# A change to a kernel

A Trainium2 kernel in raw Bass. Each change is traced through the code before it is run; then its result is given, and at the end why.

## The inputs

From the reference program:

~~~python
kernel_name = 'mk_metaformer_d1_conv_nhwc128_2ec4f1'
~~~

The reference program's inputs, by name, type and shape:

~~~text
x: float32 [4, 32, 128, 128]
L0_conv_key_w: float32 [1, 16, 16, 9, 2]
L0_conv_key_skip_w: float32 [1, 16]
L0_conv_key_skip_b: float32 [16]
L0_conv_query_w: float32 [1, 16, 16, 9, 2]
L0_conv_query_skip_w: float32 [1, 16]
L0_conv_query_skip_b: float32 [16]
L0_conv_value_w: float32 [1, 16, 16, 9, 2]
L0_conv_value_skip_w: float32 [1, 16]
L0_conv_value_skip_b: float32 [16]
L0_conv_proj_w: float32 [16, 1, 32, 17, 2]
L0_conv_proj_skip_w: float32 [16, 1]
L0_conv_proj_skip_b: float32 [1]
L0_conv_norm1_g: float32 [1]
L0_conv_norm1_b: float32 [1]
L0_conv_attn_norm_g: float32 [1]
L0_conv_attn_norm_b: float32 [1]
L0_conv_norm2_g: float32 [1]
L0_conv_norm2_b: float32 [1]
L0_conv_mixer_w1: float32 [1, 1, 32, 17, 2]
L0_conv_mixer_skip_w1: float32 [1, 1]
L0_conv_mixer_skip_b1: float32 [1]
L0_conv_mixer_norm_g1: float32 [1]
L0_conv_mixer_norm_b1: float32 [1]
L0_conv_mixer_w2: float32 [1, 1, 32, 17, 2]
L0_conv_mixer_skip_w2: float32 [1, 1]
L0_conv_mixer_skip_b2: float32 [1]
L0_conv_mixer_norm_g2: float32 [1]
L0_conv_mixer_norm_b2: float32 [1]
L0_conv_mixer_out_g: float32 [1]
L0_conv_mixer_out_b: float32 [1]
L0_ffn_W: float32 [128, 128]
L0_ffn_V: float32 [128, 128]
L0_ffn_gamma: float32 [128]
L0_ffn_beta: float32 [128]
~~~

## The kernel

This version passes the check below. Parts that the changes do not touch are left out, as marked.

~~~python
from contextlib import ExitStack
import numpy as np
import concourse.bass as bass
from concourse import mybir
F32 = mybir.dt.float32
I32 = mybir.dt.int32
ALU = mybir.AluOpType
ACT = mybir.ActivationFunctionType
AX = mybir.AxisListType
NT, H, W = 128, 128, 128
NB, TB = 4, 32
NH, HG = 16, 4
MH, MW = 32, 16
MODES = MW * 2 * MH
LH, LW = 16, 8
NF = 65
PIX = H * W
# ... lines 18 to 28 stand in the diff
MIX_ACT = 4
LAG_LN, LAG_TR, LAG_MV, LAG_W, LAG_WX, LAG_BN = 6, 7, 8, 9, 10, 12
STEPS, BURN = 16, 8
GUESS = 0.5
Q = H // STEPS
CHUNKS = TB * Q
# ... lines 35 to 42 stand in the diff
ROW_AT = {n: (i, 1) for i, n in enumerate(SCALARS)}
for _i, _n in enumerate(["query_skip_w", "key_skip_w", "value_skip_w", "proj_skip_w"]):
    ROW_AT[_n] = (len(SCALARS) + NH * _i, NH)
# ... lines 46 to 49 left out
def constants():
    n = np.arange(128)
    def func(f, k):
# ... lines 53 to 75 stand in the diff
    basis17 = np.concatenate([cw, sw[:, 1:]], 1) / 128
    fr = np.zeros((128, 128))
    fr[:64] = np.concatenate([ch.T, -sh.T], 0)
    block = np.zeros((128, 512))
    for j in range(4):
        block[32 * j:32 * j + 16, 128 * j:128 * j + 128] = 2 * cw.T[1:17]
# ... lines 82 to 88 stand in the diff
        x += p.shape[1]
    return np.concatenate(out, 1).astype(np.float32), at
CONST, CONST_AT = constants()
def metaformer(nc, t, out):
    x_tok = t["x"].rearrange("b s h w -> (b s) h w")
    x_row = t["x"].rearrange("b s h w -> h (b s) w")
    out_row = out.rearrange("b s h w -> h (b s) w")
    ctx = ExitStack()
    with ctx:
# ... lines 98 to 101 left out
        PS = ctx.enter_context(nc.psum_tensor("PS", [128, 8, 512], F32))
        CST = sb("CST", [128, CONST.shape[1]])
        def const(name):
# ... lines 105 to 116 stand in the diff
        BIG3 = sb("BIG3", [128, PIX])
        SML = sb("SML", [128, 2624])
# ... lines 119 to 124 left out
            v = a.rearrange(" ".join(names) + " -> (" + " ".join(names) + ")") if len(names) > 1 else a
            return v.unsqueeze(0)
# ... lines 127 to 143 stand in the diff
        w_key = wcp[:, 1376:1664].rearrange("n (h w v) -> n h w v", h=LH, v=2)
        w_qry = wcp[:, 1664:1952].rearrange("n (h w v) -> n h w v", h=LH, v=2)
        wy = BIG3[0:NH, 10276:11812].rearrange("n (w k h) -> n w k h", k=3, h=MH)
        wtmp = BIG3[0:NH, 15824:16336].rearrange("n (w h) -> n w h", h=MH)
# ... lines 148 to 164 stand in the diff
        prob = BIG3[:, 512:1024].rearrange("t (n s) -> t n s", s=TB)
        stmp = BIG3[:, 1024:1536].rearrange("t (n s) -> t n s", s=TB)
        g_s = BIG3[:, 1536:1664]
        cbd = BIG3[:, 1664:1792]
# ... lines 169 to 172 left out
        smax = BIG3[:, 2112:2128]
        ssum = BIG3[:, 2128:2144]
# ... lines 175 to 181 stand in the diff
        x_mix = BIG3[:, 5632:5632 + 512 * MIX_RING].rearrange("t (k w h) -> t k w h", k=MIX_RING, h=H)
        zt = BIG3[0:64, 0:4096].rearrange("k (t p) -> k t p", p=32)
        ta1 = BIG3[:, 4096:8192].rearrange("k (g n) -> k g n", n=H)
# ... lines 185 to 201 left out
        ts = BIG3[:, 10336:11872].rearrange("t (w k h) -> t w k h", k=3, h=MH)
# ... lines 203 to 207 left out
        ln_r = SML[:, 1024:1152]
        ln_b = SML[:, 1152:1280]
        w_t = SML[:, 1280:1408]
        v_t = SML[:, 1408:1536]
# ... lines 212 to 222 left out
        def s(name):
            if name not in scn:
                scn[name] = len(scn)
                assert len(scn) <= 54
            return sc[:, scn[name]:scn[name] + 1]
        def prm(name):
            a, n = ROW_AT[name]
            return PRM[:, a:a + n]
        def modes(a):
            return a.rearrange("t (w v h) -> t w v h", v=2, h=MH)
# ... lines 233 to 238 stand in the diff
                sems[name] = sem(name)
            return sems[name]
        def bank(k):
            return PS[:, k, :]
        cx_ps = PS[:, 0:2, :].rearrange("t a n -> t (a n)")
# ... lines 244 to 250 stand in the diff
            u, j = n // 2, n % 2
# ... lines 252 to 259 left out
        def emptied(e, name, n):
            if (n + 1) // 2:
                e.wait_ge(S(name + "_act"), (n + 1) // 2)
            if n // 2:
                e.wait_ge(S(name + "_dve"), n // 2)
        def empty(e, name, n0, n1, move):
            act = e is scalar_engine
            for n in range(n0, n1):
                if (n % 2 == 0) == act:
                    e.wait_ge(S(name + "_filled"), n + 1)
# ... lines 270 to 281 stand in the diff
            return lambda e, n: copy(e, zt[:, :, 4 * n:4 * n + 4],
# ... lines 283 to 323 left out
        small = ctx.enter_context(nc.allow_non_contiguous_dma("weights' columns"))
# ... lines 325 to 335 stand in the diff
            for name, a in (("value_w", 1088), ("key_w", 1376), ("query_w", 1664)):
                sp.dma_start(wcp[:, a:a + 288], t[name].rearrange("o n h w v -> n (o h w v)")).then_inc(S("w_in"), 16)
            sp.dma_start(wcp[:, 1952:1953], t["value_skip_w"].rearrange("o n -> n o")).then_inc(S("w_in"), 16)
            sp.dma_start(wcp[:, 1953:1954], t["proj_skip_w"]).then_inc(S("w_in"), 16)
            sp.dma_start(w_t, t["W"]).then_inc(S("w_in"), 16)
# ... lines 341 to 361 stand in the diff
                    sp.wait_ge(S("xa"), g - 2)
                sp.dma_start(stage[:, g % 3, :, :],
                             x_row[:, 4 * g:4 * g + 4, :]).then_inc(S(f"stage_in{g % 3}"), 16)
            for g in range(G4):
                sp.wait_ge(S("result"), g + 1)
                sp.dma_start(out_row[:, 4 * g:4 * g + 4, :],
                             a0[:, 4 * g:4 * g + 4, :]).then_inc(S("stored"), 16)
            sp.wait_ge(S("stored"), 16 * G4)
        SMALL_IN = 10
        @block.gpsimd
        def _(pool):
            seq = [0]
            def link(ins):
                seq[0] += 1
# ... lines 376 to 392 stand in the diff
            def a(part, k):
                return w_val[:, 8 * k:8 * k + 8, 1:9, part].rearrange("n h w -> n w h")
            for part in range(2):
                link(pool.tensor_scalar(wy[:, :, 1 + part, :], b(part), wv, None, ALU.mult))
            for k, lo in enumerate(lows):
# ... lines 398 to 403 left out
                for part in range(2):
# ... lines 405 to 407 left out
                    pool.wait_ge(S("wy"), 2 * k + part + 1)
            wy_re, wy_im = wy[:, :, 1, :], wy[:, :, 2, :]
            link(pool.tensor_tensor(wy[:, :, 0, :], wy_re, wy_im, ALU.add))
# ... lines 411 to 416 stand in the diff
                        pool.wait_ge(S("mix_filled"), g + 1 - MIX_RING)
# ... lines 418 to 451 left out
        def _(pe):
            def mm(o, l, rhs, start=True, stop=True, **k):
                return pe.matmul(o, l, rhs, start=start, stop=stop, **k)
# ... lines 455 to 526 stand in the diff
                for b in range(NB):
                    tb = slice(TB * b, TB * b + TB)
                    last = mm(PS[tb, 5, :], xlow_t[:, part, tb], u[:, :, tb], n == 0, n == 3,
                              skip_group_check=True)
            last.then_inc(S("s_filled"), 1)
            def attend(hg):
                pe.wait_ge(S("prod"), HG * (hg + 1))
                for a in range(2):
                    for k in range(2):
                        for b in range(NB):
                            tb = slice(TB * b, TB * b + TB)
                            v = prod(4 * hg + b)[:, 8 * k:8 * k + 8]
                            rhs = v[:, :, 0::2, :] if a else v[:, :, 1:2, :].to_broadcast([128, 8, 2, MH])
# ... lines 540 to 556 stand in the diff
            last.then_inc(S("cx_filled"), 1)
            attend(2).then_inc(S("prod_used"), 1)
            attend(3)
            mm(PS[0:1, 6, 0:1], ones[0:1, 0:1], ones[0:1, 0:1]).then_inc(S("y_filled"), 1)
            pe.wait_ge(S("dg"), 1)
            mm(PS[:, 6, 384:512], ones, dg).then_inc(S("bc_filled"), 1)
            def transposes(i, z3, n, zb):
                if n % 4 == 0:
                    pe.wait_ge(S(f"z3_{i}"), n // 4 + 1)
                for p in range(4 * n, 4 * n + 4):
                    part, w = p // 16, p % 16
                    last = tr(PS[0:64, zb + n % 4, 128 * (p % 4):128 * (p % 4) + 128], z3[:, w, 1 - part:3 - part, :])
                last.then_inc(S(f"zt{i}_filled"), 1)
            def rows(i, ta, tb):
# ... lines 571 to 578 left out
            for g in range(32):
# ... lines 580 to 588 left out
                if g == 3:
                    pe.wait_ge(S("kap_dg"), 1)
                    mm(PS[:, 3, 0:128], ones, dg).then_inc(S("kap_filled"), 1)
# ... lines 592 to 602 left out
            def pair(u, ta, banks, filled):
                for a in range(2):
                    for j in range(2):
                        rows = slice(64 * j, 64 * j + 64)
# ... lines 607 to 658 left out
            for i in range(G4 + LAG_W):
# ... lines 660 to 674 left out
                if g >= 0:
# ... lines 676 to 678 left out
                    mm(bank(2 + g % 2), w_t, ln_w[:, g % 2]).then_inc(S("wx_filled"), 1)
            pe.wait_ge(S("bn"), G4)
            mm(PS[:, 7, 511:512], v_t, ones[:, 0:1]).then_inc(S("v_sum_filled"), 1)
            def sweep(n, k0, j0, turns):
                for dj in range(0 if j0 == 0 else 1, 2):
                    for g in range(GR):
# ... lines 685 to 688 left out
                        mm(sums(g, dj), v_t, at(y_s, g, j0) if dj else start(g)).then_inc(S("vy"), 1)
                def turn(i):
                    for dj in range(2):
                        for g in range(GR):
                            pe.wait_ge(S("state"), i * (2 * GR) + (GR * (k0 + dj) + g + 1 - GR))
                            mm(sums(g, dj), v_t, at(y_s, g, i * 2 + (j0 + dj - 1))).then_inc(S("vy"), 1)
                turns((STEPS - j0) // 2, turn)
            def judge(p):
                pe.wait_ge(S("gap"), 1)
                tr(PS[0:1, 0, 0:128], s("gap")).then_inc(S("gap_filled"), 1)
# ... lines 699 to 707 left out
        def _(act):
# ... lines 709 to 711 left out
            def root(o, i):
# ... lines 713 to 741 stand in the diff
                last = act.activation(u_ii[:, n, :], xlow_t[:, 1, :], ACT.Copy, scale=mqn[:, n:n + 1])
            last.then_inc(S("u_act"), 1)
            load_table(ACT.Exp)
            act.wait_ge(S("s_shift"), 1)
# ... lines 746 to 751 stand in the diff
            act.wait_ge(S("cx"), 1)
            act.activation(sq_dump, cx, ACT.Square, accum_out=s("p_cx")).then_inc(S("p_cx"), 1)
            act.wait_ge(S("ma"), 1)
# ... lines 755 to 760 stand in the diff
            for g in range(32):
# ... lines 762 to 767 left out
                act.activation(a0[:, :, 4 * g:4 * g + 4],
                               PS[:, 4 + g % 4, :].rearrange("h (w t) -> h t w", w=4), ACT.Copy).then_inc(S("a0"), 1)
# ... lines 770 to 773 left out
            for i in range(G4 + LAG_M2):
                if i < G4:
                    act.wait_ge(S("u_sum"), i + 1)
                    v = four(m1, i)
                    act.activation(v, v, ACT.Gelu, bias=s("cu")).then_inc(S("m1"), 1)
# ... lines 779 to 793 left out
            for i in range(G4 + LAG_WX):
# ... lines 795 to 798 left out
                if 0 <= g < G4:
                    act.wait_ge(S("ln2_coef"), g // 4 + 1)
                    for n in range(4 * g, 4 * g + LN2_ACT[g % 2]):
                        last = act.activation(m1[:, n, :], a0[:, n, :], ACT.Identity,
                                              scale=ln_r[:, n:n + 1], bias=ln_b[:, n:n + 1])
# ... lines 804 to 818 left out
            def sweep(n, k0, j0, turns):
                for dj in range(2):
                    for g in range(GR):
                        if j0 and dj == 0:
                            act.activation(at(y_s, g, j0), wx_step[:, g, :, j0:j0 + 1, :], ACT.Sigmoid,
                                           scale=s("bs"), bias=s("bb_guess")).then_inc(S("state"), 1)
                        else:
                            act.wait_ge(S("vy_wx"), GR * (k0 + dj - 1) + g + 1)
                            act.activation(at(y_s, g, j0 + dj), sums(g, dj), ACT.Sigmoid,
                                           bias=s("bb")).then_inc(S("state"), 1)
                def turn(i):
                    for dj in range(2):
                        for g in range(GR):
                            act.wait_ge(S("vy_wx"), i * (2 * GR) + (GR * (k0 + dj - 1) + g + 1))
                            act.activation(at(y_s, g, i * 2 + (j0 + dj)), sums(g, dj),
                                           ACT.Sigmoid, bias=s("bb")).then_inc(S("state"), 1)
# ... lines 835 to 837 left out
        def _(dve):
            seq = [0]
            def link(ins):
                seq[0] += 1
                ins.then_inc(S("dve_seq"), 1)
                dve.wait_ge(S("dve_seq"), seq[0])
            TT, TS, STT = dve.tensor_tensor, dve.tensor_scalar, dve.scalar_tensor_tensor
            roots = [0]
            def ask_root(i, eps):
                TS(s("rt"), i, eps, None, ALU.add).then_inc(S("root_of"), 1)
            def inv_root(o, i, eps, times=None):
                ask_root(i, eps)
                take_root(o, times)
# ... lines 851 to 860 left out
            def ln_moments(c, src, rows, eps, keep):
                st = ln_st[:, c % 2]
                link(ln_rows(c, src, rows))
                d, m, dd, v = ln_tmp[:, 4, :], ln_tmp[:, 2 + c % 2, :], ln_tmp[:, 5, :], ln_tmp[:, 6, :]
                TT(m, st[:, :, 1], st[:, :, 4], ALU.add)
                TT(v, st[:, :, 2], st[:, :, 5], ALU.add)
                link(TT(d, st[:, :, 1], st[:, :, 4], ALU.subtract))
                TS(v, v, 1.0 / W, None, ALU.mult)
                link(STT(dd, d, 0.25, d, ALU.mult, ALU.mult))
                keep = keep[:, XR * c:XR * c + XR] if keep is not None else d
                link(TT(keep, dd, v, ALU.add))
                TS(ln_tmp[:, c % 2, :], keep, eps, None, ALU.add).then_inc(S("root_of"), 1)
            def ln_coefs(c, done):
                roots[0] += 1
                dve.wait_ge(S("root"), roots[0])
                rs, b = ln_r[:, XR * c:XR * c + XR], ln_b[:, XR * c:XR * c + XR]
                link(dve.reciprocal(rs, rs))
# ... lines 878 to 904 stand in the diff
            TT(aqk[:, 0, :], aqk[:, 0, :], wq, ALU.add)
            TT(pswv, prm("proj_skip_w"), prm("value_skip_w"), ALU.mult)
            link(TT(aqk[:, 2, :], aqk[:, 2, :], wk, ALU.add))
            for part, (p, q, op) in enumerate((((0, 2), (1, 3), ALU.add), ((0, 3), (1, 2), ALU.subtract))):
                link(TT(mqk[:, part, :], aqk[:, p[0], :], aqk[:, p[1], :], ALU.mult))
                link(TT(mqt, aqk[:, q[0], :], aqk[:, q[1], :], ALU.mult))
                link(TT(mqk[:, part, :], mqk[:, part, :], mqt, op))
# ... lines 912 to 941 stand in the diff
            TT(u_rr, mb, xb[0], ALU.mult).then_inc(S("u_dve"), 1)
            TT(u_ri, mb, xb[1], ALU.mult).then_inc(S("u_dve"), 1)
# ... lines 944 to 950 stand in the diff
                tb = slice(TB * b, TB * b + TB)
                last = TS(g_c[tb, :], PS[tb, 6, 384 + TB * b:384 + TB * b + TB], sc[tb, scn["s1"]:scn["s1"] + 1],
# ... lines 953 to 956 left out
            dve.wait_ge(S("s_filled"), 1)
            link(TT(scr, stmp, PS[:, 5, :].rearrange("t (n s) -> t n s", s=TB), ALU.add))
            link(dve.tensor_reduce(smax, scr, AX.X, ALU.max))
            TT(scr, scr, smax.unsqueeze(2).to_broadcast([128, NH, TB]), ALU.subtract).then_inc(S("s_shift"), 1)
            def products(hg, b0=0, b1=NB):
                if hg >= 2:
                    dve.wait_ge(S("prod_used"), hg - 1)
                for b in range(b0, b1):
                    TT(prod(4 * hg + b), xrep[:, b], wr[:, hg], ALU.mult).then_inc(S("prod"), 1)
# ... lines 966 to 970 left out
            TT(prob, prob, ssum.unsqueeze(2).to_broadcast([128, NH, TB]), ALU.mult).then_inc(S("prob"), 1)
# ... lines 972 to 974 left out
            link(dve.tensor_reduce(c32, stmp.rearrange("t n s -> t s n"), AX.X, ALU.add))
            for b in range(NB):
# ... lines 977 to 982 stand in the diff
            dve.wait_ge(S("k1_filled"), 1)
# ... lines 984 to 998 left out
            TS(dg, ident, s("al"), None, ALU.mult).then_inc(S("dg"), 1)
# ... lines 1000 to 1005 left out
            TS(dg, ident, s("kappa"), None, ALU.mult).then_inc(S("kap_dg"), 1)
# ... lines 1007 to 1018 left out
            dve.tensor_copy(kap, PS[:, 3, 0:NT]).then_inc(S("kap"), 1)
# ... lines 1020 to 1214 left out
~~~

## The check

Each version is built for the chip and then run in the instruction-level simulator with its race detector on. The run must end, and the outputs must be finite and agree with the reference within bounds. A version can fail by a data race, a semaphore race, a deadlock, NaN or inf, wrong values, a read of memory that it has not written, or a refusal by the build. The simulator fills memory that was never written with NaN and refuses most reads of bytes that still belong to an earlier tile. The race detector takes semaphore waits and drains, with what follows from them, as order. Queue order serves between TensorE's matmuls and transposes, except in the row-tile case below; on another engine it does not order a compute instruction's write after an earlier compute instruction's read, whatever the distance. It also counts as data races, when nothing orders them, two engines on one PSUM bank and 32-partition quadrant, reads included; two matmuls from different row tiles of one tiling mode into one bank and quadrant; and two Pool instructions in which different Q7 cores both read or both write the same 16 partitions, the cores being counted from each operand's start partition. A wait on an engine's compute instruction covers its earlier compute instructions. Most reads of SBUF or PSUM bytes last written under another tensor's name are refused, padding included.

## Change 1, to the kernel above

~~~diff
--- before.py
+++ after.py
@@ -18,11 +18,11 @@
 LN_C_EPS, EPS = 1e-6, 1e-5
 XC = 8
 XR = H // XC
-LN_DVE, LN_POOL = 4, 6
+LN_POOL = 9
 G4 = NT // 4
 P2_T = 12
-P1_MOVE = 122
 P2_MOVE = 128
+P1_T, P1_MOVE = 7, 122
 LN2_ACT = (4, 3)
 LAG_P2, LAG_M2 = 5, 7
 MIX_RING = 5
@@ -35,8 +35,7 @@
 GR = NB
 TOL = 1e-5
 FUNCS = [("c", 0), ("c", 32)] + [("c", k) for k in range(1, 32)] + [("s", k) for k in range(1, 33)]
-COS = {k: i for i, (f, k) in enumerate(FUNCS) if f == "c"}
-SIN = {k: i for i, (f, k) in enumerate(FUNCS) if f == "s"}
+ROWS = [("c", k) for k in range(33)] + [("s", k) for k in range(1, 33)]
 SCALARS = ["norm1_g", "attn_norm_g", "attn_norm_b", "norm2_g", "norm2_b", "mixer_norm_g1",
            "mixer_norm_b1", "mixer_norm_g2", "mixer_out_g", "mixer_out_b", "mixer_skip_w1",
            "mixer_skip_b1", "mixer_skip_w2"]
@@ -53,23 +52,28 @@
         a = 2 * np.pi * n * k / 128
         return np.cos(a) if f == "c" else np.sin(a)
     half = np.array([2 ** -0.5 if f == "c" and k in (0, 32) else 1 for f, k in FUNCS])
-    basis = np.stack([func(f, k) for f, k in FUNCS], 1) / 128 * half
-    g = np.zeros((128, 64))
-    for k in range(32):
-        g[:, k] = func("c", k) * (1 if k == 0 else 2 ** 0.5)
-    for k in range(1, 32):
-        g[:, 31 + k] = func("s", k) * 2 ** 0.5
-    g = g * 8 / 128
-    gram = g * 2 ** 0.5
+    basis = np.stack([func(f, k) * (2 ** -0.5 if (f, k) == ("c", 0) else 1) for f, k in ROWS], 1) / 128
+    gram = np.stack([func(f, k) for f, k in FUNCS[:64]], 1) / 128 * half[:64] * 16
     edge = np.zeros((128, 2, 64))
     for i, (f, k) in enumerate(FUNCS[:64]):
         edge[:, 0, i] = func(f, k) * half[i]
         edge[:, 1, i] = {"c": 1, "s": -1}[f] * func("s" if f == "c" else "c", k) * half[i]
-    edge = edge.reshape(128, 128) / 128 * (8 / 128 * 2 ** 0.5)
+    edge = edge.reshape(128, 128) / 128 * (8 * 2 ** 0.5)
     h = np.concatenate([np.arange(16), np.arange(-16, 0)])
     ah = 2 * np.pi * np.outer(n, h) / 128
     ch, sh = np.cos(ah), np.sin(ah)
-    row_modes = np.concatenate([ch, -sh, -sh, -ch], 1) / 128
+    modes = np.zeros((2, 64, 2, 2, 16))
+    for w in range(1, 17):
+        c, sn = FUNCS.index(("c", w)), FUNCS.index(("s", w))
+        modes[0, c, :, 0, w - 1] = 1
+        modes[0, sn, :, 1, w - 1] = -1
+        modes[1, sn, :, 0, w - 1] = -1, 1
+        modes[1, c, :, 1, w - 1] = -1, 1
+    modes = modes.reshape(128, 64) / 16
+    modes0 = np.zeros((128, 32))
+    modes0[:64] = modes[:64, :32] * 2 ** 0.5
+    fold = np.zeros((128, 32))
+    fold[np.arange(128), np.arange(128) % 32] = 1
     aw = 2 * np.pi * np.outer(n, np.arange(17)) / 128
     cw, sw = np.cos(aw), np.sin(aw)
     col_modes = np.concatenate([cw, -sw, -sw, -cw, sw, cw], 1) / 128
@@ -82,7 +86,7 @@
         block[32 * j + 16:32 * j + 32, 128 * j:128 * j + 128] = 2 * sw.T[1:17]
     at, out, x = {}, [], 0
     for name, p in (("ident", np.eye(128)), ("basis", basis), ("gram", gram), ("edge", edge),
-                    ("row_modes", row_modes), ("col_modes", col_modes), ("basis17", basis17),
+                    ("modes", modes), ("modes0", modes0), ("fold", fold), ("col_modes", col_modes), ("basis17", basis17),
                     ("fr", fr), ("block", block), ("ones", np.ones((128, 128)))):
         at[name] = (x, p.shape[1])
         out.append(p)
@@ -105,12 +109,12 @@
             a, n = CONST_AT[name]
             return CST[:, a:a + n]
         ident, basis, gram_fn, edge_fn = const("ident"), const("basis"), const("gram"), const("edge")
-        row_modes, col_modes, basis17 = const("row_modes"), const("col_modes"), const("basis17")
+        modes_fn, modes0_fn, fold = const("modes"), const("modes0"), const("fold")
+        col_modes, basis17 = const("col_modes"), const("basis17")
         def const_on(name, n):
             a = CONST_AT[name][0]
             return CST[:, a:a + n]
-        basis17_on = const_on("basis17", P2_MOVE)
-        basis_on = const_on("basis", P1_MOVE)
+        basis17_on, basis_on = const_on("basis17", P2_MOVE), const_on("basis", P1_MOVE)
         fr, block_w, ones = const("fr"), const("block"), const("ones")
         BIG1 = sb("BIG1", [128, PIX])
         BIG2 = sb("BIG2", [128, PIX])
@@ -127,17 +131,13 @@
         x_t = BIG1[:, :].rearrange("t (h w) -> t h w", w=W)
         m1 = BIG1[:, :].rearrange("h (t w) -> h t w", w=W)
         y_s = BIG1[:, :].rearrange("d (q j t) -> d q j t", q=Q, t=NT)
-        x_w = BIG2[:, :].rearrange("w (h t) -> w h t", t=NT)
+        u_rr, u_ri, u_ir, u_ii = [BIG1[:, 2048 * k:2048 * k + 2048].rearrange("m (n t) -> m n t", t=NT)
+                                  for k in range(4)]
+        x_h = BIG2[:, :].rearrange("h (t w) -> h t w", w=W)
         a0 = BIG2[:, :].rearrange("h (t w) -> h t w", w=W)
-        rx = BIG2[:, 0:4096].rearrange("f (j t) -> f j t", t=NT)
-        u_rr = BIG2[:, 4096:6144].rearrange("m (n t) -> m n t", t=NT)
-        u_ri = BIG2[:, 6144:8192].rearrange("m (n t) -> m n t", t=NT)
-        u_ir = BIG2[:, 8192:10240].rearrange("m (n t) -> m n t", t=NT)
-        u_ii = BIG3[:, 2144:4192].rearrange("m (n t) -> m n t", t=NT)
-        wr = BIG2[:, 10240:16384].rearrange("p (g w k h) -> p g w k h", g=4, k=3, h=MH)
-        row_var = BIG3[:, 2816:2944]
-        vr = BIG3[:, 2944:3072]
-        p1 = BIG3[:, 0:NF * NT].rearrange("h (f t) -> h f t", t=NT)
+        wr = BIG2[:, 0:6144].rearrange("p (g w k h) -> p g w k h", g=4, k=3, h=MH)
+        rx = BIG2[:, 8192:12288].rearrange("f (j t) -> f j t", t=NT)
+        rs = BIG3[:, 0:NF * NT].rearrange("w (f t) -> w f t", t=NT)
         wcp = BIG3[0:NH, 8320:8320 + 1088 + 3 * 288 + 2]
         w_proj = wcp[:, 0:1088].rearrange("n (h w v) -> n h w v", h=MH, v=2)
         w_val = wcp[:, 1088:1376].rearrange("n (h w v) -> n h w v", h=LH, v=2)
@@ -148,17 +148,17 @@
         aqk = BIG3[:, 12352:12416].rearrange("m (k n) -> m k n", n=NH)
         mqk = BIG3[:, 12320:12352].rearrange("m (k n) -> m k n", n=NH)
         wqk = BIG3[:, 12288:12304]
-        qk_c = BIG3[0:NH, 7600:8112].rearrange("n (k w h) -> n k w h", k=4, h=LH)
+        qk_c = SML[0:NH, 0:512].rearrange("n (k w h) -> n k w h", k=4, h=LH)
         mqt = BIG3[:, 11940:11956]
         mqn = BIG3[:, 11956:11972]
         xlow = SML[:, 0:256].rearrange("t (v w h) -> t v w h", v=2, w=LW)
         xlow_t = SML[:, 256:512].rearrange("m (v t) -> m v t", v=2)
         edge_t = SML[0:64, 512:640]
+        gx = SML[:, 640:768]
+        row_var = SML[:, 1600:1728]
         pswv = BIG3[:, 12304:12320]
         PRM = BIG3[:, 12544:12544 + ROW_N]
         gf = BIG3[:, 12416:12544]
-        row_sum = BIG3[:, 14800:15312].rearrange("w (k t) -> w k t", t=NT)
-        edge_x = BIG3[:, 11972:12228].rearrange("w (k t) -> w k t", t=NT)
         t0 = BIG3[:, 14800:15824]
         prob_t = BIG3[:, 15824:16336].rearrange("p (g t) -> p g t", g=4)
         scr = BIG3[:, 0:512].rearrange("t (n s) -> t n s", s=TB)
@@ -175,7 +175,8 @@
         cx = BIG3[:, 14800:15824]
         sq_dump = BIG3[:, 0:1024]
         xrep = BIG3[:, 4192:10336].rearrange("p (b w k h) -> p b w k h", b=4, k=3, h=MH)
-        PROD_AT = [(BIG2, 0), (BIG2, 1536), (BIG3, 10336), (BIG3, 2144)] + [(BIG2, 4096 + 1536 * b) for b in range(4)]
+        PROD_AT = [(BIG2, 8192), (BIG2, 9728), (BIG3, 10336), (BIG3, 2144),
+                   (BIG2, 6144), (BIG2, 11264), (BIG2, 12800), (BIG2, 14336)]
         def prod(n):
             tile, a = PROD_AT[n % 8]
             return tile[:, a:a + 1536].rearrange("p (w k h) -> p w k h", k=3, h=MH)
@@ -233,6 +234,8 @@
         z3_1 = BIG3[:, 4096:5632].rearrange("t (w k h) -> t w k h", k=3, h=MH)
         z3_2 = BIG3[:, 9216:10752].rearrange("t (w k h) -> t w k h", k=3, h=MH)
         wy_rows = nc.dram_tensor("wy_rows", [NH, 3 * MW * MH], F32).ap()
+        xn_tok = nc.dram_tensor("xn_rows", [NT, H, W], F32).ap()
+        xn_row = xn_tok.rearrange("t h w -> h t w")
         sems = {}
         def S(name):
             if name not in sems:
@@ -244,7 +247,7 @@
         y_ps = PS[:, 2:4, :].rearrange("t a n -> t (a n)")
         modes_ps = PS[:, 4:6, :].rearrange("t a n -> t (a n)")
         LN2_DVE = np.cumsum([LN2_ACT[g % 2] < 4 for g in range(G4)]).tolist()
-        P1_N = [min(7, NT - 7 * g) for g in range((NT + 6) // 7)]
+        P1_N = [min(P1_T, NT - P1_T * g) for g in range((NT + P1_T - 1) // P1_T)]
         P2_N = [min(P2_T, NT - P2_T * g) for g in range((NT + P2_T - 1) // P2_T)]
         X1_AT = {k: ((k - 1) // 7, 68 * ((k - 1) % 7)) for k in range(1, 16)} | {0: (2, 68), 16: (2, 102)}
         def four(x, n):
@@ -270,12 +273,15 @@
                     move(e, n).then_inc(S(name + ("_act" if act else "_dve")), 1)
         def copy(e, o, i):
             return e.activation(o, i, ACT.Copy) if e is scalar_engine else e.tensor_copy(o, i)
-        def move_col(e, n):
-            return copy(e, x_w[:, 4 * n:4 * n + 4, :].rearrange("w h t -> w (h t)"), bank(n % 4))
-        def move_p1(e, n):
+        def move_rs(e, n):
             k = P1_N[n]
-            return copy(e, p1[:, :, 7 * n:7 * n + k],
-                        PS[:, n % 4, 0:NF * k].rearrange("h (t f) -> h f t", f=NF))
+            return copy(e, rs[:, :, P1_T * n:P1_T * n + k],
+                        PS[:, n % 4, 0:NF * k].rearrange("w (t f) -> w f t", f=NF))
+        def mode_parts():
+            v = PS[:, 4:6, :].rearrange("t a (k s v w) -> t s w v (a k)", k=8, s=2, v=2)
+            yield slice(0, 16), v[:, 0]
+            yield slice(31, 16, -1), v[:, 1, :, :, 1:16]
+            yield slice(16, 17), v[:, 1, :, :, 0:1]
         def move_rx(e, n):
             return copy(e, rx[:, 4 * n:4 * n + 4, :].rearrange("f j t -> f (j t)"), bank(n % 4))
         def move_zt(base):
@@ -325,11 +331,12 @@
         block = ctx.enter_context(nc.Block())
         @block.sync
         def _(sp):
-            sp.dma_start(ident, t["const"][:, 0:128]).then_inc(S("ident_in"), 16)
+            n = CONST_AT["edge"][0]
+            sp.dma_start(CST[:, 0:n], t["const"][:, 0:n]).then_inc(S("basis_in"), 16)
             for c in range(XC):
-                rows = slice(XR * c, XR * c + XR)
-                sp.dma_start(x_t[:, rows, :], x_tok[:, rows, :]).then_inc(S(f"x_in{c}"), 16)
-            sp.dma_start(CST[:, 128:], t["const"][:, 128:]).then_inc(S("const_in"), 16)
+                tokens = slice(XR * c, XR * c + XR)
+                sp.dma_start(x_h[:, tokens, :], x_row[:, tokens, :]).then_inc(S(f"x_in{c}"), 16)
+            sp.dma_start(CST[:, n:], t["const"][:, n:]).then_inc(S("const_in"), 16)
             for name, (a, n) in ROW_AT.items():
                 sp.dma_start(PRM[:, a:a + n], flat(t[name]).to_broadcast([128, n])).then_inc(S("prm"), 16)
             sp.dma_start(wcp[:, 0:1088], t["proj_w"].rearrange("n o h w v -> n (o h w v)")).then_inc(S("w_in"), 16)
@@ -341,21 +348,34 @@
             sp.dma_start(v_t, t["V"]).then_inc(S("w_in"), 16)
             sp.dma_start(s("gamma"), t["gamma"].unsqueeze(1)).then_inc(S("w_in"), 16)
             sp.dma_start(s("beta"), t["beta"].unsqueeze(1)).then_inc(S("w_in"), 16)
+            for c in range(XC):
+                sp.wait_ge(S("ln_act"), c + 1)
+                sp.wait_ge(S("ln_pool"), c + 1)
+                tokens = slice(XR * c, XR * c + XR)
+                sp.dma_start(xn_row[:, tokens, :], x_h[:, tokens, :]).then_inc(S(f"xn_out{c}"), 16)
             sp.wait_ge(S("wy3"), 2)
             sp.dma_start(wy_rows, wy.rearrange("n w k h -> n (w k h)")).then_inc(S("wy_out"), 16)
             sp.wait_ge(S("wy_out"), 16)
-            sp.wait_ge(S("p1_filled"), len(P1_N))
-            sp.wait_ge(S("edge_x"), 1)
+            for c in range(3):
+                sp.wait_ge(S(f"xn_out{c}"), 16)
+            sp.wait_ge(S("gram"), 2)
             for hg in range(NH // HG):
                 for n in range(HG):
                     sp.dma_start(wr[TB * n:TB * n + TB, hg].rearrange("s w k h -> s (w k h)"),
                                  wy_rows[HG * hg + n:HG * hg + n + 1, :].to_broadcast([TB, 3 * MW * MH])).then_inc(S("rep"), 16)
             sp.wait_ge(S("ts"), 3)
             sp.wait_ge(S("rx_filled"), 8)
+            sp.wait_ge(S("edge_t_filled"), 1)
             for b in range(NB):
                 for n in range(HG):
                     sp.dma_start(xrep[TB * n:TB * n + TB, b].rearrange("s w k h -> s (w k h)"),
                                  ts[TB * b:TB * b + TB].rearrange("t w k h -> t (w k h)")).then_inc(S("rep"), 16)
+            sp.wait_ge(S("s_filled"), 1)
+            for c in range(XC):
+                sp.wait_ge(S(f"xn_out{c}"), 16)
+            for c in range(XC):
+                rows = slice(XR * c, XR * c + XR)
+                sp.dma_start(x_t[:, rows, :], xn_tok[:, rows, :]).then_inc(S("xt_in"), 16)
             sp.wait_ge(S("ma"), 1)
             for g in range(G4):
                 if g >= 3:
@@ -376,17 +396,19 @@
                 ins.then_inc(S("pool_seq"), 1)
                 pool.wait_ge(S("pool_seq"), seq[0])
             for c in range(XC):
+                if c == XC - 2:
+                    pool.wait_ge(S("w_in"), 16 * SMALL_IN)
+                    for k, (wt, part) in enumerate(((w_qry, 0), (w_qry, 1), (w_key, 0), (w_key, 1))):
+                        last = pool.tensor_copy(qk_c[:, k, :, :], wt[:, :, 1:9, part].rearrange("n h w -> n w h"))
+                    last.then_inc(S("qk_c"), 1)
                 pool.wait_ge(S("ln_coef"), c + 1)
-                for row in range(XR * c + LN_DVE, XR * c + LN_DVE + LN_POOL):
-                    last = pool.tensor_scalar(x_t[:, row, :], x_t[:, row, :], ln_r[:, row:row + 1],
-                                              ln_b[:, row:row + 1], ALU.mult, ALU.add)
+                for n in range(XR * c, XR * c + LN_POOL):
+                    last = pool.tensor_scalar(x_h[:, n, :], x_h[:, n, :], ln_r[:, n:n + 1],
+                                              ln_b[:, n:n + 1], ALU.mult, ALU.add)
                 last.then_inc(S("ln_pool"), 1)
-            pool.wait_ge(S("w_in"), 16 * SMALL_IN)
+            pool.memset(gf, 0.0).then_inc(S("gf_zero"), 1)
             wv, ps = wcp[:, 1952:1953], wcp[:, 1953:1954]
             lows = [slice(0, 8), slice(24, 32)]
-            for k, (wt, part) in enumerate(((w_qry, 0), (w_qry, 1), (w_key, 0), (w_key, 1))):
-                last = pool.tensor_copy(qk_c[:, k, :, :], wt[:, :, 1:9, part].rearrange("n h w -> n w h"))
-            last.then_inc(S("qk_c"), 1)
             def b(part, lo=None, w=MW):
                 v = w_proj[:, :, 1:1 + w, part] if lo is None else w_proj[:, lo, 1:1 + w, part]
                 return v.rearrange("n h w -> n w h")
@@ -411,6 +433,7 @@
             pool.tensor_scalar(wy[:, :, 0, :], wy[:, :, 0, :], -1.0, None, ALU.mult).then_inc(S("wy3"), 1)
             pool.tensor_tensor(wy_im, wy_im, wy_re, ALU.subtract).then_inc(S("wy3"), 1)
             pool.wait_ge(S("prod"), NH)
+            pool.wait_ge(S("xt_in"), 16 * XC)
             for g in range(32):
                 if g % MIX_ACT != MIX_ACT - 1:
                     if g >= MIX_RING:
@@ -455,72 +478,70 @@
             def tr(o, i):
                 n = i.partition_size() if callable(i.partition_size) else i.partition_size
                 return pe.matmul(o, i, ident[0:n, 0:n], is_transpose=True, start=True, stop=True)
-            def gram(n):
-                emptied(pe, "col", n + 1)
-                for h in range(4 * n, 4 * n + 4):
-                    last = mm(PS[:, 7, 0:128], x_w[:, h, :], x_w[:, h, :], h == 0, h == H - 1)
-                return last
-            pe.wait_ge(S("ident_in"), 16)
+            def gram(b, q0, q1):
+                tb = slice(TB * b, TB * b + TB)
+                for q in range(q0, q1):
+                    for j in range(4):
+                        v = x_h[:, tb, 4 * q + j]
+                        last = mm(PS[TB * j:TB * j + TB, 7, tb], v, v, q == 0, q == W // 4 - 1, skip_group_check=True)
+                if q1 == W // 4:
+                    last.then_inc(S("gram"), 1)
+            pe.wait_ge(S("basis_in"), 16)
             for c in range(XC):
                 pe.wait_ge(S("ln_act"), c + 1)
-                pe.wait_ge(S("ln_dve"), c + 1)
                 pe.wait_ge(S("ln_pool"), c + 1)
-                for n in range(4 * c, 4 * c + 4):
-                    if n >= 4:
-                        emptied(pe, "col", n - 3)
-                    for h in range(4 * n, 4 * n + 4):
-                        last = tr(PS[:, n % 4, 128 * (h % 4):128 * (h % 4) + 128], x_t[:, h, :])
-                    last.then_inc(S("col_filled"), 1)
-                    if n >= 4:
-                        gram(n - 4)
-            pe.wait_ge(S("w_in"), 16 * SMALL_IN)
-            pe.wait_ge(S("prm"), 16 * len(ROW_AT))
-            pe.wait_ge(S("qk_c"), 1)
-            for k in range(4):
-                tr(PS[:, 4, 16 * k:16 * k + 16], qk_c[:, k, :, :])
-            tr(PS[:, 5, 0:128], w_t)
-            tr(PS[:, 5, 128:256], v_t).then_inc(S("wt_filled"), 1)
-            for n in range(28, 31):
-                gram(n)
-            gram(31).then_inc(S("gf_filled"), 1)
+                for n in range(XR * c, XR * c + XR):
+                    g, j = n // P1_T, n % P1_T
+                    if j == 0 and g >= 4:
+                        pe.wait_ge(S("rs"), g - 3)
+                    last = mm(PS[:, g % 4, NF * j:NF * j + P1_MOVE], x_h[:, n, :], basis_on)
+                    if j == P1_N[g] - 1:
+                        last.then_inc(S("rs_filled"), 1)
+                if c >= 2:
+                    gram((c - 2) // 2, 16 * (c % 2), 16 * (c % 2) + 16)
+                if c == XC - 2:
+                    pe.wait_ge(S("w_in"), 16 * SMALL_IN)
+                    pe.wait_ge(S("qk_c"), 1)
+                    for k in range(4):
+                        tr(PS[:, 4, 16 * k:16 * k + 16], qk_c[:, k, :, :])
+                    tr(PS[:, 5, 0:128], w_t)
+                    tr(PS[:, 5, 128:256], v_t).then_inc(S("wt_filled"), 1)
             pe.wait_ge(S("const_in"), 16)
-            for g, k in enumerate(P1_N):
-                if g >= 4:
-                    emptied(pe, "p1", g - 3)
-                for j in range(k):
-                    last = mm(PS[:, g % 4, NF * j:NF * j + P1_MOVE], x_w[:, :, 7 * g + j], basis_on)
-                last.then_inc(S("p1_filled"), 1)
-            emptied(pe, "p1", len(P1_N))
-            pe.wait_ge(S("edge_x"), 1)
-            for k in range(2):
-                last = mm(PS[0:64, 6, 256:384], edge_fn[:, 64 * k:64 * k + 64], edge_x[:, k, :], k == 0, k == 1)
-            last.then_inc(S("edge_t_filled"), 1)
-            pe.wait_ge(S("wt"), 1)
-            for w in range(1, 17):
-                o = PS[:, 4 + (w - 1) // 8, 64 * ((w - 1) % 8):64 * ((w - 1) % 8) + 64]
-                mm(o, p1[:, COS[w], :], row_modes[:, 0:64], True, False)
-                last = mm(o, p1[:, SIN[w], :], row_modes[:, 64:128], False, True)
-            last.then_inc(S("modes_filled"), 1)
+            pe.wait_ge(S("vr"), 1)
+            mm(PS[:, 6, 0:1], row_var, ones[:, 0:1]).then_inc(S("v0_filled"), 1)
+            pe.wait_ge(S("rs"), len(P1_N))
             for j in range(8):
                 if j >= 4:
                     emptied(pe, "rx", j - 3)
                 for half in range(2):
                     o = PS[64 * half:64 * half + 64, j % 4, :]
                     f = 32 * half + 4 * j
-                    last = mm(o, gram_fn, p1[:, f:f + 4, :])
+                    last = mm(o, gram_fn, rs[:, f:f + 4, :])
                 last.then_inc(S("rx_filled"), 1)
-                if j == 4:
-                    pe.wait_ge(S("xlow"), 1)
-                    tr(PS[:, 4, 0:128], xlow[:, 0, :, :])
-                    tr(PS[:, 4, 128:256], xlow[:, 1, :, :]).then_inc(S("xlow_filled"), 1)
+            for k in range(2):
+                last = mm(PS[0:64, 6, 384:512], edge_fn[:, 64 * k:64 * k + 64], rs[:, 32 * k + 32, :], k == 0, k == 1)
+            last.then_inc(S("edge_t_filled"), 1)
+            pe.wait_ge(S("wt"), 1)
             emptied(pe, "rx", 8)
-            pe.wait_ge(S("gf"), 1)
-            for j in range(32):
-                mm(PS[:, 7, 0:128], rx[:, j, :], rx[:, j, :], j == 0, False)
+            mm(PS[:, 4, 0:32], rx[0:64, 0, :], modes0_fn[0:64, :])
+            mm(PS[:, 4, 32:64], rx[:, 16, :], modes_fn[:, 32:64])
+            for k in range(1, 16):
+                last = mm(PS[:, 4 + k // 8, 64 * (k % 8):64 * (k % 8) + 64], rx[:, k, :], modes_fn)
+            last.then_inc(S("modes_filled"), 1)
+            def low_gram(j0, j1):
+                for j in range(j0, j1):
+                    f = rx[0:64 if j == 0 else 128, j, :]
+                    mm(PS[:, 7, 128:256], f, f, j == 0, False)
+            low_gram(0, 14)
+            pe.wait_ge(S("xlow"), 1)
+            tr(PS[:, 6, 0:128], xlow[:, 0, :, :])
+            tr(PS[:, 6, 128:256], xlow[:, 1, :, :]).then_inc(S("xlow_filled"), 1)
+            low_gram(14, 32)
             pe.wait_ge(S("edge_t"), 1)
-            mm(PS[:, 7, 0:128], edge_t, edge_t, False, True).then_inc(S("g_filled"), 1)
+            mm(PS[:, 7, 128:256], edge_t, edge_t, False, True).then_inc(S("g_filled"), 1)
             pe.wait_ge(S("g_s"), 1)
             tr(PS[:, 6, 384:512], g_s).then_inc(S("g_t_filled"), 1)
+            pe.wait_ge(S("t0"), 1)
             pe.wait_ge(S("u_dve"), 3)
             pe.wait_ge(S("u_act"), 1)
             for n, (part, u) in enumerate(((0, u_rr), (1, u_ri), (1, u_ir), (0, u_ii))):
@@ -540,17 +561,24 @@
                             last = mm(PS[tb, 2 + k, :], prob_t[:, hg, tb], rhs, hg == 0 and a == 0,
                                       hg == 3 and a == 1, skip_group_check=True)
                 return last
+            gram(3, 0, 32)
             pe.wait_ge(S("prob"), 1)
             for k in range(4):
                 last = tr(PS[:, 4, 128 * k:128 * k + 128], prob[:, 4 * k:4 * k + 4, :])
             last.then_inc(S("pt_filled"), 1)
             pe.wait_ge(S("prob_t"), 1)
+            pe.wait_ge(S("gx"), 1)
+            for b in range(NB):
+                tb = slice(TB * b, TB * b + TB)
+                last = mm(PS[tb, 6, 256:288], fold, gx[:, tb])
+            last.then_inc(S("gf_filled"), 1)
             attend(0).then_inc(S("prod_used"), 1)
             pe.wait_ge(S("cbd"), 1)
             tr(PS[:, 6, 0:128], cbd).then_inc(S("c_filled"), 1)
             attend(1).then_inc(S("prod_used"), 1)
             pe.wait_ge(S("cft"), 1)
             tr(PS[:, 6, 128:256], cft)
+            pe.wait_ge(S("gf"), 1)
             mm(PS[:, 6, 256:384], cft, gf).then_inc(S("k1_filled"), 1)
             for k in range(2):
                 last = mm(bank(k), cft, t0[:, 512 * k:512 * k + 512])
@@ -713,29 +741,40 @@
                 roots[0] += 1
                 act.wait_ge(S("root_of"), roots[0])
                 act.activation(o, i, ACT.Sqrt).then_inc(S("root"), 1)
+            def spectra(c):
+                for n in range(len(P1_N)):
+                    if (P1_T * n + P1_N[n] - 1) // XR == c:
+                        act.wait_ge(S("rs_filled"), n + 1)
+                        move_rs(act, n).then_inc(S("rs"), 1)
             for c in range(XC):
                 root(ln_r[:, XR * c:XR * c + XR], ln_tmp[:, c % 2, :])
+                act.wait_ge(S("ln_coef"), c + 1)
+                for n in range(XR * c + LN_POOL, XR * c + XR):
+                    last = act.activation(x_h[:, n, :], x_h[:, n, :], ACT.Identity,
+                                          scale=ln_r[:, n:n + 1], bias=ln_b[:, n:n + 1])
+                last.then_inc(S("ln_act"), 1)
                 if c:
-                    empty(act, "col", 4 * c - 4, 4 * c, move_col)
-                act.wait_ge(S("ln_coef"), c + 1)
-                for row in range(XR * c + LN_DVE + LN_POOL, XR * c + XR):
-                    last = act.activation(x_t[:, row, :], x_t[:, row, :], ACT.Identity,
-                                          scale=ln_r[:, row:row + 1], bias=ln_b[:, row:row + 1])
-                last.then_inc(S("ln_act"), 1)
-            empty(act, "col", 4 * XC - 4, 4 * XC, move_col)
+                    spectra(c - 1)
             act.wait_ge(S("wt_filled"), 1)
             act.activation(aqk.rearrange("m k n -> m (k n)"), PS[:, 4, 0:64], ACT.Copy)
             act.activation(w_t, PS[:, 5, 0:128], ACT.Copy)
             act.activation(v_t, PS[:, 5, 128:256], ACT.Copy).then_inc(S("wt"), 1)
+            spectra(XC - 1)
             root(s("s1"), s("rt"))
+            for c in (4, 5):
+                act.wait_ge(S(f"xn_out{c}"), 16)
+            act.wait_ge(S("gram"), 3)
+            empty(act, "rx", 0, 8, move_rx)
             act.wait_ge(S("s1"), 1)
-            empty(act, "p1", 0, len(P1_N), move_p1)
-            act.wait_ge(S("t0"), 1)
             act.wait_ge(S("wy_out"), 16)
+            act.wait_ge(S("modes_filled"), 1)
             for part in range(2):
-                act.activation(ts[:, :, 2 - 2 * part, :], modes(modes_ps)[:, :, part, :], ACT.Copy,
-                               scale=s("s1")).then_inc(S("ts"), 1)
-            empty(act, "rx", 0, 8, move_rx)
+                for h, v in mode_parts():
+                    last = act.activation(ts[:, :, 2 - 2 * part, h], v[:, :, part], ACT.Copy, scale=s("s1"))
+                last.then_inc(S("ts"), 1)
+            for h, v in mode_parts():
+                last = act.activation(modes(t0)[:, :, :, h], v, ACT.Copy)
+            last.then_inc(S("t0"), 1)
             act.wait_ge(S("m_low"), 1)
             act.wait_ge(S("rx_filled"), 8)
             for n in range(NH):
@@ -746,6 +785,14 @@
             act.activation(prob, scr, ACT.Exp).then_inc(S("s_exp"), 1)
             act.wait_ge(S("pt_filled"), 1)
             act.activation(prob_t.rearrange("p g t -> p (g t)"), bank(4), ACT.Copy).then_inc(S("prob_t"), 1)
+            act.wait_ge(S("gram"), 4)
+            act.activation(gx, PS[:, 7, 0:NT], ACT.Copy).then_inc(S("gx"), 1)
+            act.wait_ge(S("gf_filled"), 1)
+            act.wait_ge(S("gf_zero"), 1)
+            for b in range(NB):
+                tb = slice(TB * b, TB * b + TB)
+                last = act.activation(gf[tb, tb], PS[tb, 6, 256:288], ACT.Copy)
+            last.then_inc(S("gf"), 1)
             load_table(ACT.Sqrt)
             act.wait_ge(S("cx_filled"), 1)
             act.activation(cx, cx_ps, ACT.Copy).then_inc(S("cx"), 1)
@@ -755,6 +802,7 @@
             act.activation(ztmp, ma, ACT.Square, accum_out=s("p_ma")).then_inc(S("p_ma"), 1)
             def mix_columns(g):
                 act.activation(x_mix[:, g % MIX_RING], columns(g), ACT.Copy).then_inc(S("x_mix_act"), 1)
+            act.wait_ge(S("xt_in"), 16 * XC)
             mix_columns(MIX_ACT - 1)
             root(s("al"), s("rt"))
             root(s("rm"), s("rt"))
@@ -878,27 +926,14 @@
                 STT(b, ln_tmp[:, 2 + c % 2, :], -0.5, rs, ALU.mult, ALU.mult).then_inc(S(done), 1)
                 dve.wait_ge(S(done), c + 1)
             dve.wait_ge(S("x_in0"), 16)
-            ln_moments(0, x_t, range(XR), LN_C_EPS, row_var)
+            ln_moments(0, x_h, range(XR), LN_C_EPS, row_var)
             for c in range(XC):
                 if c + 1 < XC:
                     dve.wait_ge(S(f"x_in{c + 1}"), 16)
-                    ln_moments(c + 1, x_t, range(XR), LN_C_EPS, row_var)
+                    ln_moments(c + 1, x_h, range(XR), LN_C_EPS, row_var)
                 ln_coefs(c, "ln_coef")
-                for row in range(XR * c, XR * c + LN_DVE):
-                    last = TS(x_t[:, row, :], x_t[:, row, :], ln_r[:, row:row + 1], ln_b[:, row:row + 1], ALU.mult, ALU.add)
-                last.then_inc(S("ln_dve"), 1)
-                if c:
-                    empty(dve, "col", 4 * c - 4, 4 * c, move_col)
-            empty(dve, "col", 4 * XC - 4, 4 * XC, move_col)
-            link(TT(vr, row_var, ln_r, ALU.mult))
-            link(TT(vr, vr, ln_r, ALU.mult))
-            link(dve.tensor_reduce(s("v0"), vr, AX.X, ALU.add))
-            link(TS(s("v0"), s("v0"), 1.0 / H, None, ALU.mult))
-            dve.wait_ge(S("prm"), 16 * len(ROW_AT))
-            inv_root(s("s1"), s("v0"), EPS, prm("norm1_g"))
-            dve.tensor_copy(s("x0"), s("s1")).then_inc(S("s1"), 1)
-            dve.wait_ge(S("gf_filled"), 1)
-            dve.tensor_copy(gf, PS[:, 7, 0:NT]).then_inc(S("gf"), 1)
+            link(TT(row_var, row_var, ln_r, ALU.mult))
+            TT(row_var, row_var, ln_r, ALU.mult).then_inc(S("vr"), 1)
             dve.wait_ge(S("wt"), 1)
             wq, wk = prm("query_skip_w"), prm("key_skip_w")
             TT(wqk, wq, wk, ALU.mult)
@@ -912,30 +947,25 @@
             link(TT(mqk[:, 0, :], mqk[:, 0, :], wqk, ALU.subtract))
             link(TS(mqk[:, :, :], mqk[:, :, :], 128.0, None, ALU.mult))
             link(TS(mqn, mqk[:, 1, :], -1.0, None, ALU.mult))
-            emptied(dve, "col", 32)
-            for k in range(8):
-                empty(dve, "p1", 2 * k, 2 * k + 2, move_p1)
-                half = slice(64 * (k % 2), 64 * (k % 2) + 64)
-                last = dve.tensor_reduce(row_sum[:, k // 2, half], x_w[:, k // 2::4, half].rearrange("w h t -> w t h"),
-                                         AX.X, ALU.add)
-            link(last)
-            TT(edge_x[:, 0, :], row_sum[:, 0, :], row_sum[:, 2, :], ALU.subtract)
-            TT(edge_x[:, 1, :], row_sum[:, 1, :], row_sum[:, 3, :], ALU.subtract).then_inc(S("edge_x"), 1)
-            empty(dve, "p1", 16, len(P1_N), move_p1)
-            dve.wait_ge(S("modes_filled"), 1)
-            dve.tensor_copy(t0, modes_ps).then_inc(S("t0"), 1)
+            dve.wait_ge(S("v0_filled"), 1)
+            link(TS(s("v0"), PS[:, 6, 0:1], 1.0 / H, None, ALU.mult))
+            dve.wait_ge(S("prm"), 16 * len(ROW_AT))
+            inv_root(s("s1"), s("v0"), EPS, prm("norm1_g"))
+            dve.tensor_copy(s("x0"), s("s1")).then_inc(S("s1"), 1)
+            for c in (4, 5):
+                dve.wait_ge(S(f"xn_out{c}"), 16)
+            dve.wait_ge(S("gram"), 3)
+            empty(dve, "rx", 0, 8, move_rx)
+            dve.wait_ge(S("edge_t_filled"), 1)
+            dve.tensor_copy(edge_t, PS[0:64, 6, 384:512]).then_inc(S("edge_t"), 1)
             dve.wait_ge(S("ts"), 2)
             for part in range(2):
                 for k, lo in enumerate((slice(0, 8), slice(24, 32))):
                     last = dve.tensor_copy(xlow[:, part, :, 8 * k:8 * k + 8], ts[:, 0:LW, 2 - 2 * part, lo])
             last.then_inc(S("xlow"), 1)
             TT(ts[:, :, 1, :], ts[:, :, 0, :], ts[:, :, 2, :], ALU.add).then_inc(S("ts"), 1)
-            empty(dve, "rx", 0, 4, move_rx)
             dve.wait_ge(S("xlow_filled"), 1)
-            dve.tensor_copy(xlow_t.rearrange("m v t -> m (v t)"), PS[:, 4, 0:256]).then_inc(S("m_low"), 1)
-            empty(dve, "rx", 4, 8, move_rx)
-            dve.wait_ge(S("edge_t_filled"), 1)
-            dve.tensor_copy(edge_t, PS[0:64, 6, 256:384]).then_inc(S("edge_t"), 1)
+            dve.tensor_copy(xlow_t.rearrange("m v t -> m (v t)"), PS[:, 6, 0:256]).then_inc(S("m_low"), 1)
             dve.wait_ge(S("m_low"), 1)
             mb = mqk[:, 0, :].unsqueeze(2).to_broadcast([128, NH, NT])
             xb = [xlow_t[:, k, :].unsqueeze(1).to_broadcast([128, NH, NT]) for k in range(2)]
@@ -944,7 +974,7 @@
             mb = mqk[:, 1, :].unsqueeze(2).to_broadcast([128, NH, NT])
             TT(u_ir, mb, xb[0], ALU.mult).then_inc(S("u_dve"), 1)
             dve.wait_ge(S("g_filled"), 1)
-            TS(g_s, PS[:, 7, 0:NT], s("s1"), None, ALU.mult).then_inc(S("g_s"), 1)
+            TS(g_s, PS[:, 7, 128:128 + NT], s("s1"), None, ALU.mult).then_inc(S("g_s"), 1)
             dve.wait_ge(S("g_t_filled"), 1)
             dve.memset(cbd, 0.0)
             for b in range(NB):
@@ -977,6 +1007,9 @@
                 tb = slice(TB * b, TB * b + TB)
                 last = dve.tensor_copy(cbd[tb, tb], c32[tb, :])
             last.then_inc(S("cbd"), 1)
+            for c in (3, 6, 7):
+                dve.wait_ge(S(f"xn_out{c}"), 16)
+            dve.wait_ge(S("gram"), 4)
             products(1)
             dve.wait_ge(S("c_filled"), 1)
             STT(cft, PS[:, 6, 0:NT], s("s1"), ident, ALU.mult, ALU.add).then_inc(S("cft"), 1)
~~~

### Trace

1. Hunks in order.
 - Constants: `LN_POOL = 9`, `P1_T`, `ROWS`, new `basis`, `gram`, `edge`, `modes`, `modes0`, `fold`.
 - Views: `x_h` on BIG2; `u_*` on BIG1; `wr` BIG2 0:6144; `rx` BIG2 8192:12288; `rs` BIG3 0:8320; `qk_c`, `gx`, `row_var` on SML; new `PROD_AT`; DRAM `xn_rows`.
 - Helpers: `move_rs`, `mode_parts`.
 - SP: loads into `x_h`, stores `xn_out{c}`, reloads `x_t` with `xt_in`.
 - Pool: LN on 9 tokens a chunk, `qk_c` inside the loop, `gf` memset.
 - PE: row spectra in banks 0-3, block gram in bank 7, `v0` and edge in bank 6, modes in 4-5, `fold` into bank 6, new `gf` wait; the `prm` wait is gone.
 - ACT: LN, `spectra`, `ts`/`t0`, `gx`, `gf`.
 - DVE: the v0/s1 block moves below the query/key block; new waits on `xn_out` and `gram`.

2. Is the algebra kept? `rs` rows are c0..c32, s1..s32. For `rx`, half 0 takes rows 4j.. and half 1 takes 32+4j.., so slot k holds c_k above s_k, and slot 0 holds c0 above c32. `low_gram` takes only `rx[0:64, 0]`. The c0 weight is 2^-.5/128·16/128 = 8√2/128², the old weight; the others are 16/128², also the old weight. Edge uses rows 32 and 64, which are c32 and s32, with 8√2/128² as before. This closes.

3. Modes: for +k, re = CwCk − SwSk and im = −CwSk − SwCk; for −k the `-1, 1` entries flip the S_k terms. `modes/16` undoes the 16, and `modes0` undoes 2^-.5. `slice(31, 16, -1)` pairs h=31 with k=1 and h=17 with k=15; h=16 takes slot 0, s=1, which `rx[:, 16, :]` with `modes_fn[:, 32:64]` fills. Each operand has at most three free dims. Closes.

4. Basis overrun: column 65·6+122 = 512 ends the bank. `basis_on` reads CST 128:250, and the first DMA brings 0:257. Closes on `basis_in`.

5. Do the PE/ACT loops deadlock? There are 19 groups. In chunk 7, group 18 waits `rs` ≥ 15. By the end of `spectra(6)` every group ending at or below token 111 has been moved, that is groups 0..15, so `rs` reaches 16. ACT's chunk 7 LN needs only `ln_coef`. `qk_c` comes from Pool at c=6, before its `ln_coef` wait. PE's `vr` comes from DVE before its `wt` wait. No cycle.

6. BIG2 reuse. `wr` overlays tokens 0..47: SP waits `xn_out0..2` and `gram` ≥ 2, which PE reaches at c=5 after the spectra of those tokens. `rx` overlays tokens 64..95: both movers wait `xn_out4,5` and `gram` ≥ 3. The later products overlay tokens 48.. and 88..127: DVE waits `xn_out3,6,7` and `gram` ≥ 4. `x_t` overwrites `u_*` only after `s_filled`. Closes.

7. Who orders the PRM reads? SP writes with `sp.dma_start(PRM[:, a:a + n], ...).then_inc(S("prm"), 16)`. DVE now runs `dve.wait_ge(S("wt"), 1)`, then `wq, wk = prm("query_skip_w"), prm("key_skip_w")` and `TT(wqk, wq, wk, ALU.mult)`. Its `dve.wait_ge(S("prm"), 16 * len(ROW_AT))` stands after that whole block, before `inv_root`. Does `wt` bring the order? ACT raises `wt` after `wt_filled`; PE raises that after `w_in` and `qk_c`. The old PE line `pe.wait_ge(S("prm"), ...)` is deleted. Pool's `qk_c` waits only `w_in`. The earlier DVE waits, apart from `link`'s own on `dve_seq`, are `x_in`, `root` and `ln_coef`; none is `prm`.

8. Could `w_in`, issued later on the same SP queue, cover the `prm` DMAs? The Trainium skill's DMA page says completion is not FIFO per issuing engine, and that only a DMA's own full increment shows its data landed. So the PRM write and the DVE read of `wq`, `wk` are unordered. This is a data race on SBUF on every schedule.

9. Bank 7: gram(0..2) and `low_gram` are PE in order. The `start` of block b clears bits only, and the finished blocks' data stays. DVE reads 128:256 after `g_filled`, and PE writes again only after `g_s`. ACT reads bank 7 into `gx` after `gram` ≥ 4. Closes.

10. Bank 6, early. The `v0` read on DVE precedes its first rx move, and PE waits `rx_dve` before the edge matmul. The `xlow` transposes follow `xlow`, which follows DVE's edge copy. Closes.

11. Bank 6, late. PE writes `PS[tb, 6, 256:288]` and raises `gf_filled`. ACT then reads `act.activation(gf[tb, tb], PS[tb, 6, 256:288], ACT.Copy)`. Meanwhile PE goes through `attend(0)`, waits `cbd`, and issues `tr(PS[:, 6, 0:128], cbd)` into the same bank and all four quadrants. Its only wait on ACT's copies, `pe.wait_ge(S("gf"), 1)`, comes after this and after `tr(PS[:, 6, 128:256], cft)`. `prod` and `cbd` come from DVE. DVE lines 966-970 and 972-974 are left out, but they are unchanged, and ACT's next signal after `gf` is `cx`, which itself needs PE's later `cx_filled`. DVE's read `STT(cft, PS[:, 6, 0:NT], ...)` is also unordered with ACT's read. The Trainium skill's PSUM page counts different columns of one bank and quadrant as a collision, reads included. This is a second race.

12. `gf` bytes: Pool memset raises `gf_zero`, ACT waits it, PE waits `gf`. Closes. `xn_rows` reads wait all eight `xn_out`. Closes.

13. Ranking: the PRM read with its semaphore wait placed too late is met first and holds on every schedule. The bank 6 conflict between PE's `cbd` transpose and ACT's `gf` copy follows later. Both are data races; nothing traced points to a build refusal or a hang before them. The forecast is a data race.

Verdict before the run: it fails with a data race (chance of passing: 4 in 100).

### Result

The version failed with a data race.

~~~text
PsumBankConflict: PSUM bank conflict (core 0): PE WRITE(PS) and the earlier Activation READ(PS) both use PSUM bank 6, partitions 0-31, and nothing orders them: the earlier instruction is Activation instruction #121 and engine PE is only synchronized with Activation instructions through #120.
Prior Instruction I-3325 : ACT Activation wait:S[gf_zero]>=1 out=[dt.float32@BIG3_set+12416:[[16384, 32], [1, 32]]] in=[dt.float32@PS_set+3328:[[4096, 32], [1, 32]], 0, 1, 0] func=ActivationFunctionType.Copy 
Current Instruction I-1549 :  PE Matmult wait:S[cbd]>=1 out=[dt.float32@PS_set+3072:[[4096, 128], [1, 128]]] in=[dt.float32@CST_set:[[1416, 128], [1, 128]], dt.float32@BIG3_set+1664:[[16384, 128], [1, 128]]] start_tensor_calc=True stop_tensor_calc=True is_transpose=True tile_size=(128, 128) tile_position=(0, 0)  update:S[c_filled]++1
~~~

## Trying a fix

Step 11: offset 3072 is bank 6, column 0, PE's `cbd` transpose; 3328 is column 256, ACT's first `gf` copy, partitions 0-31. PE must wait `gf` before that transpose. Step 7's late `prm` wait, absent from this message, is moved up too.

~~~diff
--- before.py
+++ after.py
@@ -575,9 +575,9 @@
             attend(0).then_inc(S("prod_used"), 1)
             pe.wait_ge(S("cbd"), 1)
+            pe.wait_ge(S("gf"), 1)
             tr(PS[:, 6, 0:128], cbd).then_inc(S("c_filled"), 1)
             attend(1).then_inc(S("prod_used"), 1)
             pe.wait_ge(S("cft"), 1)
             tr(PS[:, 6, 128:256], cft)
-            pe.wait_ge(S("gf"), 1)
             mm(PS[:, 6, 256:384], cft, gf).then_inc(S("k1_filled"), 1)
             for k in range(2):
@@ -936,4 +936,5 @@
             TT(row_var, row_var, ln_r, ALU.mult).then_inc(S("vr"), 1)
             dve.wait_ge(S("wt"), 1)
+            dve.wait_ge(S("prm"), 16 * len(ROW_AT))
             wq, wk = prm("query_skip_w"), prm("key_skip_w")
             TT(wqk, wq, wk, ALU.mult)
@@ -950,5 +951,4 @@
             dve.wait_ge(S("v0_filled"), 1)
             link(TS(s("v0"), PS[:, 6, 0:1], 1.0 / H, None, ALU.mult))
-            dve.wait_ge(S("prm"), 16 * len(ROW_AT))
             inv_root(s("s1"), s("v0"), EPS, prm("norm1_g"))
             dve.tensor_copy(s("x0"), s("s1")).then_inc(S("s1"), 1)
~~~

`gf` follows all four ACT copies, so PE's transpose, and through `c_filled` DVE's `STT` read, come after them. ACT needs only `gf_filled`, `gf_zero` and earlier signals, so no cycle forms. SP issues the `prm` loads before its first wait, so the earlier DVE wait cannot block them. The matmul still follows `gf`. Left-out lines and a later hidden race or wrong value remain the risk; a pass is likely. Chance of passing: 80 in 100.

The patched version passed the check.

The pass confirms the moved `gf` wait: it cures the bank 6 fault by order, giving up the overlap of ACT's `gf` copies with PE's `cbd` transpose; the patched version was not run on a chip. No run tested the `prm` hunk alone or reported that fault, so its need is unproven. It holds DVE's query/key block for the parameter loads and keeps the rest of the change.

## Why change 1 failed

The rule is in the message and in the Trainium skill's PSUM page: two engines on one bank and quadrant at once collide, whatever the columns. Before the change DVE copied `gf` out of bank 7, and DVE also raised `cbd`, so the transpose into bank 6 had no reader on ACT to wait for. A chip that overlaps the two accesses raises `PSUM_COLLISION` and can return wrong `gf` data. No run on a chip tested whether they overlap.

The trace in hindsight. The reported cause is the one in step 11, but the trace ranked another first. Steps 7, 8 and 13 blame the PRM read, which no run reported, so step 8's "This is a data race on SBUF on every schedule" and step 13's "is met first" are not borne out. Step 8 also reads the DMA page too narrowly. That page says that a semaphore increment lands only after every earlier write from its engine. The full `w_in` count includes later loads of 128 partitions, such as `w_t`. Where such a load uses all 16 engines, as is likely here, its increments follow the parameter writes, and `wt` carries that order to DVE. Step 6's "88..127" is wrong: the last product ends at 14336 + 1536 = 15872, so the tokens are 88..123, and its waits still cover them. Step 11's second pair, DVE's read with ACT's, is ordered in the patched version through `c_filled`.

To carry over. When a change adds a PSUM round trip through another engine, check that every later access by another engine to that bank and quadrant, whatever its columns, is ordered after the reader, by a wait of its own or by what follows from other waits, and not only the matmul that consumes the copied result.
